# A change to a kernel

A Trainium2 kernel in raw Bass. Each change is traced through the code before it is run; then its result is given, and at the end why.

## The inputs

The reference program's inputs, by name, type and shape:

~~~text
L0_attn_u: float32 [8, 512, 128]
L0_attn_dt: float32 [64]
L0_attn_A: float32 [64]
L0_attn_Bmat: float32 [128, 64]
L0_attn_C: float32 [64, 128]
L0_attn_D: float32 [128]
L0_attn_norm_w: float32 [128]
L0_ffn_w_red: float32 [128, 16]
L0_ffn_wg: float32 [8, 16]
L0_ffn_W1: float32 [8, 128, 256]
L0_ffn_b1: float32 [8, 256]
L0_ffn_W2: float32 [8, 256, 128]
L0_ffn_b2: float32 [8, 128]
L0_c: float32 [8, 128]
L0_wmod: float32 [128, 768]
L1_attn_Wq: float32 [1024, 128]
L1_attn_Wk: float32 [1024, 128]
L1_attn_Wv: float32 [1024, 128]
L1_attn_Wlr: float32 [32, 128]
L1_attn_Wbeta: float32 [32, 128]
L1_attn_Wo: float32 [128, 1024]
L1_attn_W_in_init: float32 [1, 64, 16, 64]
L1_attn_W_out_init: float32 [1, 64, 16, 64]
L1_ffn_Wg: float32 [128, 8]
L1_ffn_W1: float32 [8, 128, 512]
L1_ffn_b1: float32 [8, 512]
L1_ffn_W2: float32 [8, 512, 128]
L1_ffn_b2: float32 [8, 128]
L1_c: float32 [8, 128]
L1_wmod: float32 [128, 768]
~~~

## The kernel

This version passes the check below. Parts that the changes do not touch are left out, as marked.

~~~python
from contextlib import ExitStack
import concourse.bass as bass
from concourse import mybir
ALU = mybir.AluOpType
ACT = mybir.ActivationFunctionType
AX_X = mybir.AxisListType.X
F32 = mybir.dt.float32
BF16 = mybir.dt.bfloat16
I32 = mybir.dt.int32
ds = bass.ds
P = 128
B, L, C = 8, 512, 128
BP = B // 2
CH = 64
NC = L // CH
T = BP * NC
TU = T - BP
W8 = NC * C
S = 64
# ... lines 20 to 23 left out
H, D = 16, 64
HP = H // 2
HD = H * D
# ... lines 27 to 51 left out
def program(nc, A):
    ctx = ExitStack()
    with ctx:
# ... lines 55 to 58 left out
        x_sb = sb("x_sb", [P, T * C])
        mod = [sb(f"mod{l}", [P, BP * 6 * C]) for l in range(2)]
        ident = sb("ident", [P, P])
        ones_f = sb("ones_f", [P, P])
        hT = sb("hT", [P, (T + 1) * P])
        w_qkv = sb("w_qkv", [P, 3 * HD])
        w_o = sb("w_o", [P, HP * C])
        small = sb("small", [P, 512])
        masks = sb("masks", [P, 4 * P], BF16)
        before, before_own, all_ones, own_ones = (masks[:, n * P:(n + 1) * P] for n in range(4))
# ... lines 69 to 76 left out
        sums, var, rstd = small[:, 0:T], small[:, 32:32 + T], small[:, 64:64 + T]
        ln_eps, rms_eps = small[:, 96:97], small[:, 97:98]
        dt2, a2, dts, decay = (small[:, 98 + n:99 + n] for n in range(4))
        dt_terms = small[:, 102:106]
        mod_cols = [small[:, 448 + 32 * l:480 + 32 * l] for l in range(2)]
        psum = ctx.enter_context(nc.psum_tensor("psum", [P, 4096], F32))
        ps = [psum[:, 1024 * i:1024 * (i + 1)] for i in (0, 2, 1, 3)]
        xc = view(0, T * C)
        xn = [[view(2048 * k + 1024 * u, W8) for u in range(2)] for k in range(2)]
        h_rows = [view(4096 + 1024 * u, W8) for u in range(2)]
        sq = view(6144, W8)
        rms, ups = ([view(7168 + 1024 * k + L * u, L) for u in range(2)] for k in range(2))
        stats = view(9216, 6 * T)
        xs = [view(9472 + 1024 * u, W8) for u in range(2)]
# ... lines 91 to 139 left out
        back1 = view(0, 2 * BP * W8)
        h_dram = [nc.dram_tensor(f"h_rows{f}", (B * L, C), F32, kind="Internal").ap() for f in range(2)]
        o_dram = nc.dram_tensor("o_rows", (TILES0 * P, C), F32, kind="Internal").ap()
        y_dram = nc.dram_tensor("y_rows", (P + 2 * B * L, C), F32, kind="Internal").ap()
        group_stats, group_mv, group_rstd, group_bias = (small[:, a:b] for a, b in ((0, 24), (24, 32), (32, 36), (36, 40)))
        qk = [view(2048 * u, 2048) for u in range(2)]
        th = [view(4096 + 1024 * u, 1024) for u in range(2)]
        vT = [view(6144 + 1024 * u, 1024) for u in range(2)]
        v_tok = [view(8192 + 1024 * u, 1024) for u in range(2)]
        p_tok, k_tok, g_tok = view(10240, 1024), view(11264, 1024), view(12288, 1024)
        oT, w_outT = view(13312, 1024), view(14336, 1024)
        zs_at, eye_at = 15360, 23488
        zs = [view(zs_at + 2048 * u, 2048) for u in range(2)]
        wd, lr = view(19456, 1024), view(20480, 1024)
        eye = view(eye_at, D)
        back = [view(21504 + 512 * u, BP * C) for u in range(2)]
        group_x, t_tok = view(22528, BP * C), view(23040, BP * 64)
        own_f, w_lb = view(23296, P), view(23424, 64)
        w_in = [view(23552 + 2048 * bp, 1024) for bp in range(BP)]
        w_out = [view(24576 + 2048 * bp, 1024) for bp in range(BP)]
# ... lines 160 to 166 stand in the diff
        wm_in = [sem(f"wm_in{l}") for l in range(2)]
        fr_measured, fr_var, fr_std, fr_rates, fr_normed, fr_normed_too, fr_turned, fr_hT = (
            [sem(f"fr_{n}{k}") for k in range(2)] for n in ("measured", "var", "std", "rates", "normed", "normed_too", "turned", "hT"))
        fr_back, fr_rows = sem("fr_back"), sem("fr_rows")
        consts_made, dve_step, pool_step = sem("consts_made"), sem("dve_step"), sem("pool_step")
        cond_tanh, cond_spread = sem("cond_tanh"), sem("cond_spread")
        mod_mm, mod_out, cols_set = sem("mod_mm"), sem("mod_out"), sem("cols_set")
        ln_scaled, h_ready = sem("ln_scaled"), sem("h_ready")
        a0_exp, a0_par, a0_sq, a0_up, a0_rms, a0_rec, a0_scaled, a0_scan, a0_spread, a0_y, a0_gates, a0_shifted, a0_added = (
            sem("a0_" + n) for n in ("exp", "par", "sq", "up", "rms", "rec", "scaled", "scan", "spread", "y", "gates", "shifted", "added"))
        a1_w, wlb_in = sem("a1_w"), sem("wlb_in")
        group_taken, group_measured, group_var, group_std, group_rated, group_normed, group_turned, group_hT, group_tok, group_tanh, group_summed, group_rates = (
            sem("group_" + n) for n in ("taken", "measured", "var", "std", "rated", "normed", "turned", "hT", "tok", "tanh", "summed", "rates"))
        own_set = sem("own_set")
        pe_z, pe_a, pe_vt, pe_kt, pe_pv, pe_pq, pe_pk, pe_pt, pe_ow, pe_wt, pe_gout, pe_y, pe_gin = (
            sem("pe_" + n) for n in ("z", "a", "vt", "kt", "pv", "pq", "pk", "pt", "ow", "wt", "gout", "y", "gin"))
        w_set, eye_set = sem("w_set"), sem("eye_set")
        z_maxed, z_added, pa_done, s_done, am_done = (sem(n) for n in ("z_maxed", "z_added", "pa_done", "s_done", "am_done"))
# ... lines 185 to 201 left out
        o_stored = [sem(f"o_stored{u}") for u in range(2)]
        back_in = [sem(f"back_in{u}") for u in range(2)]
        hot_made = sem("hot_made")
        out_sem = sem("out_sem")
        block = ctx.enter_context(nc.Block())
        def tiles(ap, i, n=NC):
            return ap[:, ds(i * (n * C), n * C)].rearrange("p (t c) -> p t c", c=C)
        def mod_of(l, bp, j):
            return mod[l][:, ds(bp * (6 * C) + j * C, C)]
        def over_tiles(ap, n=NC):
            return ap.unsqueeze(1).to_broadcast([P, n, C])
        def finish(eng, n):
            eng.drain().then_inc(phase_end, 1)
            eng.wait_ge(phase_end, 5 * n)
        def after(eng, sem, n):
            if n > 0:
                eng.wait_ge(sem, n)
        def tile_of(t):
# ... lines 220 to 225 stand in the diff
            four = eng.value_load(t_exp_i[0:1, ds(g, 1)], min_val=0, max_val=E ** GRP - 1)
            return [((four >> (3 * t)) & (E - 1)).with_bounds(min_val=0, max_val=E - 1) for t in range(GRP)]
        @block.sync
        def _(sp):
            col = lambda v: v.rearrange("(a b) -> a b", b=1)
            row = lambda v: v.rearrange("(a b) -> a b", a=1)
            def load_x(bp):
                for be in range(2):
                    sp.dma_start(x_sb[be * CH:(be + 1) * CH, bp * W8:(bp + 1) * W8].rearrange("p (t c) -> p t c", c=C),
                                 A["L0_attn_u"][2 * bp + be].rearrange("(t p) c -> p t c", p=CH)).then_inc(x_in[bp], 16)
            load_x(0)
            for l in range(2):
                sp.dma_start(ct[:, 8 * l:8 * l + 8], A[f"L{l}_cT"]).then_inc(c_in, 16)
            for be in range(2):
                half = slice(be * S, be * S + S)
                sp.dma_start(dt2[half], col(A["L0_attn_dt"])).then_inc(dt_in, 16)
                sp.dma_start(a2[half], col(A["L0_attn_A"])).then_inc(dt_in, 16)
            sp.dma_start(wm[0], A["L0_wmod"]).then_inc(wm_in[0], 16)
# ... lines 244 to 261 left out
            wo4 = A["L1_attn_WoT"].rearrange("(j e r d) c -> e r d j c", e=2, r=2, d=D)
            for q in range(2):
                for r in range(2):
                    sp.dma_start(w_o[r * D:(r + 1) * D, q * 512:(q + 1) * 512].rearrange("d (j c) -> d j c", c=C),
                                 wo4[q ^ r, r]).then_inc(a1_w, 16)
            def load_w_in(bp):
                for be in range(2):
                    half = slice(be * 512, be * 512 + 512)
                    for r in range(2):
                        sp.dma_start(w_in[bp][r * D:(r + 1) * D, half].rearrange("d (p c) -> d p c", c=D),
                                     A["W_inT"].rearrange("(p r) d c -> r d p c", r=2)[r]).then_inc(w_set, 16)
            def load_w_out(bp):
                for be in range(2):
                    half = slice(be * 512, be * 512 + 512)
                    for r in range(2):
                        for g in range(2):
                            for q in range(2):
                                sp.dma_start(w_out[bp][q * D:(q + 1) * D, half].rearrange("d (g j r c) -> d g r j c", g=2, r=2, c=D)[:, g, r],
# ... lines 280 to 307 left out
            for n in range(2 * BP):
                r0 = P + n * NC * P
                sp.dma_start(y_dram[r0:r0 + NC * P, :].rearrange("(t p) c -> p t c", p=P),
                             hT[:, T * P:(T + 1) * P].unsqueeze(1).to_broadcast([P, NC, C])).then_inc(y_zeroed, 16)
# ... lines 312 to 324 left out
            for bp in range(BP):
                for k in range(2):
                    r0 = P + k * B * L + bp * NC * P
                    sp.dma_start(back1[:, (2 * bp + k) * W8:(2 * bp + k + 1) * W8].rearrange("p (t c) -> p t c", c=C),
                                 y_dram[r0:r0 + NC * P, :].rearrange("(t p) c -> p t c", p=P)).then_inc(y_in[bp], 16)
            for b in range(B):
                bp, be = divmod(b, 2)
                sp.wait_ge(x_final, bp + 1)
                sp.dma_start(A["out"][b].rearrange("(t p) c -> p t c", p=CH),
                             x_sb[be * CH:(be + 1) * CH, bp * W8:(bp + 1) * W8].rearrange("p (t c) -> p t c", c=C)
                             ).then_inc(out_sem, 16)
            finish(sp, 7)
            sp.wait_ge(out_sem, 16 * B)
        @block.gpsimd
        def _(pool):
            chain = Chain(pool, pool_step)
            chain.link(pool.memset(ident[:, :], 0.0))
            chain.link(pool.memset(ones_f[:, :], 1.0))
            chain.link(pool.memset(ln_eps, LN_EPS))
            chain.link(pool.memset(rms_eps, RMS_EPS))
            chain.link(pool.memset(hT[:, T * P:(T + 1) * P], 0.0))
            chain.link(pool.affine_select(out=ident[:, :], in_=ident[:, :], compare_op=ALU.not_equal, fill=1.0, base=0,
# ... lines 347 to 351 left out
            chain.link(pool.memset(before_own[0:CH, CH:P], 0.0))
            chain.link(pool.memset(own_ones[0:CH, CH:P], 0.0))
            chain.link(pool.memset(own_ones[CH:P, 0:CH], 0.0))
# ... lines 355 to 361 left out
            chain.link(pool.memset(batch_bit[0:CH], 0.0))
            chain.link(pool.memset(batch_bit[CH:P], 1.0))
# ... lines 364 to 368 left out
            for k, bp in FRONT_NORMS:
                pool.wait_ge(fr_rates[k], bp + 1)
                after(pool, fr_turned[k], bp - 1)
                for t in range(ACT_TILES, NC):
                    n = bp * NC + t
                    last = pool.tensor_scalar(xn[k][bp % 2][:, t * C:(t + 1) * C], x_sb[:, n * C:(n + 1) * C],
# ... lines 375 to 379 left out
                    pool.wait_ge(ln_scaled, bp + 1)
                    pool.tensor_tensor(tiles(xc, bp), tiles(xc, bp), over_tiles(mod_of(l, bp, j)), ALU.add).then_inc(h_ready, 1)
            def rows_of(table, n):
                return bass.IndirectOffsetOnAxis(ap=table[:, n:n + 1], axis=0)
            def gather_back(n):
                c, bp = divmod(n, BP)
                after(pool, group_taken, c - 1)
                apart(pool)
                pool.indirect_dma_start(back[c % 2][:, bp * C:(bp + 1) * C], None, o_dram[:, :], rows_of(slot_i, bp * NC + c),
                                        bounds_check=TILES0 * P - 1, oob_is_err=False).then_inc(back_in[c % 2], 16)
            finish(pool, 2)
            for u in range(2):
                pool.wait_ge(h_stored[u], 32)
            for g in range(TILES0 // GRP):
                u = g % 2
                pool.wait_ge(x_turned, g + 1)
                apart(pool)
                for t in range(GRP):
# ... lines 398 to 407 stand in the diff
                w4 = w[t % BP].rearrange("r (b p c) -> r b p c", b=2, c=D)
                d4 = wd[:, tile_of(t) * 32:tile_of(t) * 32 + 32].rearrange("r (b k p) -> r k b p", b=2, k=2)[:, k]
                pool.tensor_tensor(w4, w4, d4.unsqueeze(3).to_broadcast([P, 2, HP, D]), ALU.mult).then_inc(done, 1)
            def decay_out(t):
                pool.wait_ge(pe_ow, t + 1)
                after(pool, wout_new, t - 3)
                decay(w_out, 1, t, wout_dec)
            def decay_in(t):
                pool.wait_ge(pe_z, 2 * t + 2)
                after(pool, win_new, t - 3)
                decay(w_in, 0, t, win_dec)
            def rate(x, k, t, done):
                x3 = x.rearrange("r (h d) -> r h d", d=D)
                pool.tensor_tensor(x3, x3, lr[:, tile_of(t) * 32 + k * H:tile_of(t) * 32 + k * H + H].unsqueeze(2).to_broadcast([P, H, D]),
                                   ALU.mult).then_inc(done, 1)
            def scale_v(t):
                pool.wait_ge(vtok_out, t + 1)
                pool.wait_ge(group_rates, t // BP + 1)
# ... lines 426 to 429 left out
            def normalise_p(t, k, done):
                pool.wait_ge(z_summed, t + 1)
                if t >= TU:
                    z3 = zs[t % 2][:, 0:1024].rearrange("r (h n) -> r h n", n=CH)
                    pool.tensor_tensor(z3, z3, z_rec[t % 2][:, 0:16].unsqueeze(2).to_broadcast([P, 16, CH]), ALU.mult).then_inc(done, 1)
# ... lines 435 to 437 left out
                pool.tensor_tensor(z4, z4, r3.unsqueeze(3).to_broadcast([P, 8, 2, CH]), ALU.mult).then_inc(done, 1)
# ... lines 439 to 441 left out
            def add_y(t):
                pool.wait_ge(y_scaled, t + 1)
                x = x_sb[:, tile_of(t) * C:(tile_of(t) + 1) * C]
# ... lines 445 to 468 left out
            def fetch_rows(e):
                apart(pool)
                for t in range(2):
                    pool.indirect_dma_start(gx1[e][:, t * C:(t + 1) * C], None, h_dram[1][:, :], rows_of(ids_i, e + E * t),
                                            bounds_check=B * L - 1, oob_is_err=False).then_inc(slots_in[e % AHEAD], 16)
            def scatter_rows(e):
                pool.wait_ge(o_ready, TILES0 + e + 1)
                apart(pool)
                for t in range(2):
                    pool.indirect_dma_start(y_dram[:, :], rows_of(ids_i, e + (2 * E + E * t)), o1_st[e][:, t * C:(t + 1) * C], None,
                                            bounds_check=P + 2 * B * L - 1, oob_is_err=False).then_inc(y_scattered[e % 2], 16)
# ... lines 480 to 489 left out
            with pool.Fori(0, BP) as bp:
                pool.wait_ge(y_sum, bp + 1)
                pool.tensor_tensor(tiles(x_sb, bp), tiles(x_sb, bp), tiles(back1, bp * 2), ALU.add).then_inc(x_final, 1)
            finish(pool, 7)
        @block.scalar
        def _(act):
            act.wait_ge(c_in, 32)
            act.activation(cth, ct, ACT.Tanh, scale=0.5).then_inc(cond_tanh, 1)
            act.wait_ge(dt_in, 64)
            act.activation(dt_terms[:, 0:1], dt2, ACT.Exp, scale=-1.0).then_inc(a0_exp, 1)
            act.wait_ge(a0_par, 1)
            act.activation(decay, dt_terms[:, 3:4], ACT.Exp, scale=-1.0).then_inc(a0_exp, 1)
            act.wait_ge(consts_made, 1)
            def root(k, bp):
                a, b = bp * NC, (bp + 1) * NC
                act.wait_ge(fr_var[k], bp + 1)
                act.activation(rstd[:, a:b], var[:, a:b], ACT.Sqrt, bias=ln_eps, scale=1.0 / C).then_inc(fr_std[k], 1)
            def norm(k, bp):
                act.wait_ge(fr_rates[k], bp + 1)
                after(act, fr_turned[k], bp - 1)
                for t in range(ACT_TILES):
                    n = bp * NC + t
                    last = act.activation(xn[k][bp % 2][:, t * C:(t + 1) * C], x_sb[:, n * C:(n + 1) * C], ACT.Identity,
                                          scale=rstd[:, n:n + 1], bias=sums[:, n:n + 1])
                last.then_inc(fr_normed[k], 1)
            def columns_out(l):
                act.wait_ge(mod_mm, 1 + (2 * BP + 1) * l)
                act.activation(mod_cols[l], ps[1][:, 0:32], ACT.Copy).then_inc(mod_out, 1)
# ... lines 518 to 521 left out
            def first_hT(bp):
                act.wait_ge(cols_set, 1)
                act.wait_ge(fr_turned[0], bp + 1)
                for be in range(2):
                    b = 2 * bp + be
                    last = act.activation(hT[:, bp * W8 + be * L:bp * W8 + (be + 1) * L], ps[bp % 2][:, be * L:(be + 1) * L], ACT.Identity,
                                          scale=mod_cols[0][:, b:b + 1], bias=mod_cols[0][:, B + b:B + b + 1])
                last.then_inc(fr_hT[0], 1)
                after(act, a0_up, bp)
                for be in range(2):
                    b = 2 * bp + be
                    last = act.activation(sq[:, be * L:(be + 1) * L], ps[bp % 2][:, be * L:(be + 1) * L], ACT.Square,
                                          scale=mod_cols[0][:, b:b + 1], bias=mod_cols[0][:, B + b:B + b + 1])
                last.then_inc(a0_sq, 1)
            def rms_root(bp):
                act.wait_ge(a0_up, bp + 1)
                after(act, a0_scaled, bp - 1)
                act.activation(rms[bp % 2], ps[2][:, L:2 * L], ACT.Sqrt, bias=rms_eps, scale=1.0 / C).then_inc(a0_rms, 1)
            def spread_states(bp):
# ... lines 541 to 543 left out
                for be in range(2):
                    half = slice(be * S, be * S + S)
                    last = act.activation(xs[u][half, :].rearrange("r (t e n) -> r t e n", e=2, n=CH)[:, :, be, :],
                                          states[u][half, :].rearrange("r (t n) -> r t n", n=CH), ACT.Copy)
                last.then_inc(a0_spread, 1)
            def second_hT(bp):
                act.wait_ge(fr_turned[1], bp + 1)
                for be in range(2):
                    b = 2 * bp + be
                    last = act.activation(hT[:, bp * W8:(bp + 1) * W8].rearrange("c (t e n) -> c e t n", e=2, n=CH)[:, be],
                                          ps[0][:, be * L:(be + 1) * L].rearrange("c (t n) -> c t n", n=CH), ACT.Identity,
                                          scale=mod_cols[0][:, 2 * B + b:2 * B + b + 1], bias=mod_cols[0][:, 3 * B + b:3 * B + b + 1])
# ... lines 556 to 574 left out
            act.activation(wg_n[0:E, 0:1], wg_t[0:E, 0:1], ACT.Sqrt).then_inc(gw, 1)
# ... lines 576 to 612 left out
            def normalise():
                act.wait_ge(fr_var[0], BP + 1)
                act.activation(rstd, var, ACT.Sqrt, bias=ln_eps, scale=1.0 / C).then_inc(fr_std[0], 1)
                act.wait_ge(fr_rates[0], BP + 1)
                with act.Fori(0, BP) as bp:
                    for t in range(ACT_TILES):
                        last = act.activation(xc[:, ds(bp * W8 + t * C, C)], x_sb[:, ds(bp * W8 + t * C, C)], ACT.Identity,
                                              scale=rstd[:, ds(bp * NC + t, 1)], bias=sums[:, ds(bp * NC + t, 1)])
                    last.then_inc(fr_normed[0], 1)
            def out_of_turn():
                with act.Fori(0, 2) as i:
                    for u in range(2):
                        bp = i * 2 + u
                        act.wait_ge(fr_turned[0], bp + (BP + 1))
                        act.activation(hT[:, ds(bp * W8, W8)], ps[u][:, :], ACT.Copy).then_inc(fr_hT[0], 1)
            with act.Fori(0, TILES0 // GRP // 2) as i:
                for u in range(2):
                    act.wait_ge(hb_ready, i * (2 * GRP) + (u + 1) * GRP)
                    act.activation(hb, hb, ACT.Gelu).then_inc(hg_ready, 1)
# ... lines 632 to 649 stand in the diff
                    last = act.activation(hT[:, at:at + CH], ps[1][:, 512 + b * CH:512 + (b + 1) * CH], ACT.Identity,
                                          scale=mod_cols[1][:, b:b + 1], bias=mod_cols[1][:, B + b:B + b + 1])
                last.then_inc(group_hT, 1)
            def group_tanh_of(c):
                act.wait_ge(group_tok, c + 1)
                after(act, group_summed, c)
                act.activation(t_tok, ps[1 if c else 0][:, 512:768], ACT.Tanh, scale=0.5).then_inc(group_tanh, 1)
            def v_out(t):
                act.wait_ge(pe_pv, t + 1)
                after(act, pe_a, t - 1)
                act.activation(vT[t % 2], ps[0], ACT.Copy).then_inc(vT_out, 1)
            def v_tok_out(t):
                act.wait_ge(pe_vt, t + 1)
                after(act, pe_gout, t - 1)
                act.activation(by_pairs(v_tok[t % 2]), by_halves(ps[1]), ACT.Copy).then_inc(vtok_out, 1)
            def q_tanh(t):
                act.wait_ge(pe_pq, t + 1)
                after(act, silu_q, t)
                act.activation(th[0], ps[1], ACT.Tanh, scale=0.5).then_inc(tanh_q, 1)
            def k_tanh(t):
                act.wait_ge(pe_pk, t + 1)
                after(act, silu_k, t)
                act.activation(th[1], ps[3], ACT.Tanh, scale=0.5).then_inc(tanh_k, 1)
            def exponentials(t, jh):
                z = zs[t % 2][:, jh * 1024:(jh + 1) * 1024]
                act.wait_ge(z_centered, 2 * t + jh + 1)
                act.activation(z, z, ACT.Exp, scale=0.5).then_inc(z_exp, 1 if t < TU else 2)
            def p_tok_out(t):
                act.wait_ge(pe_pt, t + 1)
                after(act, g_done, t)
                after(act, pe_gout, t)
                act.activation(by_pairs(p_tok), by_halves(ps[3]), ACT.Copy).then_inc(ptok_out, 1)
            def k_tok_out(t):
                act.wait_ge(pe_kt, t + 1)
                after(act, pe_gin, t)
                act.activation(by_pairs(k_tok), by_halves(ps[2]), ACT.Copy).then_inc(ktok_out, 1)
            def by_pairs(x):
                return x.rearrange("r (p k d) -> r k p d", k=2, d=D)
            def by_halves(x):
                return x.rearrange("r (k p d) -> r k p d", k=2, d=D)
            def w_outT_out(t):
                act.wait_ge(pe_wt, t + 1)
                after(act, pe_a, t)
                act.activation(w_outT, ps[2], ACT.Copy).then_inc(woutT_out, 1)
            def oT_of(t):
# ... lines 695 to 704 stand in the diff
                if i % 4 == 0 and i // 4 + 1 < NC:
                    group_hT_out(i // 4 + 1)
                if i % 4 == 1 and i // 4 + 1 < NC - 1:
                    group_tanh_of(i // 4 + 1)
                if 0 <= i < TU:
                    v_out(i)
                if 0 <= i < T:
                    exponentials(i, 0)
                if 0 <= i + 1 < T:
                    q_tanh(i + 1)
                if i == -1:
                    group_tanh_of(0)
                if 0 <= i - 1 < TU:
                    k_tok_out(i - 1)
                if 0 <= i < TU:
                    exponentials(i, 1)
                if 0 <= i + 1 < TU:
                    k_tanh(i + 1)
# ... lines 723 to 730 left out
                if i % 4 == 3 and i // 4 + 2 < NC:
                    group_norm(i // 4 + 2)
# ... lines 733 to 740 left out
            for e in range(E):
                act.wait_ge(h_mm, e + (TILES0 + 1))
                for j in range(4):
                    last = act.activation(hg1[e % 2][:, j * 256:(j + 1) * 256], ps[1 + e % 2][:, j * 256:(j + 1) * 256],
                                          ACT.Gelu_apprx_tanh, bias=b1t[:, e * 4 + j:e * 4 + j + 1])
                last.then_inc(hg_ready, 1)
            finish(act, 6)
            for bp in range(BP):
                act.wait_ge(y_in[bp], 32)
                for t in range(NC):
                    at = (2 * bp + 1) * W8 + t * C
                    last = act.activation(back1[:, at:at + C], back1[:, at:at + C], ACT.Copy,
                                          scale=wk[:, T + bp * NC + t:T + bp * NC + t + 1])
# ... lines 754 to 756 left out
        def _(dve):
            chain = Chain(dve, dve_step)
            def measure(k, bp):
# ... lines 760 to 764 left out
                for n in range(a, b):
                    last = dve.bn_stats(stats[:, 6 * n:6 * n + 6], x_sb[:, n * C:(n + 1) * C])
# ... lines 767 to 800 left out
            def add_d(bp):
                dve.wait_ge(fr_normed[0], bp + 1)
                dve.wait_ge(fr_normed_too[0], bp + 1)
                dve.tensor_tensor(tiles(x_sb, bp), tiles(x_sb, bp), over_tiles(d_gated[bp]), ALU.add).then_inc(a0_shifted, 1)
            def add_y0(bp):
                dve.wait_ge(a0_y, bp + 1)
                dve.wait_ge(a0_shifted, bp + 1)
                dve.tensor_tensor(tiles(x_sb, bp), tiles(x_sb, bp), ps[3][:, :].rearrange("p (t c) -> p t c", c=C), ALU.add
# ... lines 809 to 812 left out
            for l in range(2):
                dve.tensor_scalar(st[l].rearrange("k (b n) -> k b n", n=CH),
                                  cth[:, 8 * l:8 * l + 8].unsqueeze(2).to_broadcast([P, B, CH]), 0.5, None, ALU.mult
# ... lines 816 to 823 left out
            plus = mod_cols[0].rearrange("c (k s b) -> c k s b", k=2, s=2)[:, :, 0, :]
# ... lines 825 to 943 left out
            plus = mod_cols[1].rearrange("c (k s b) -> c k s b", k=2, s=2)[:, :, 0, :]
# ... lines 945 to 964 left out
                    dve.tensor_tensor(o_st[u][:, t * C:(t + 1) * C], ps[3][:, t * C:(t + 1) * C], b2a[:, ds(e * C, C)],
                                      ALU.add).then_inc(o_ready, 1)
            def rows_out(g):
                dve.wait_ge(x_turned, g + 3)
                dve.tensor_copy(xg, ps[0][:, 0:GRP * C]).then_inc(xg_ready, 1)
            last = TILES0 // GRP - 1
            rows_out(0)
            add_bias1(0)
            with dve.Fori(0, (last - 1) // 2) as i:
                for g, u, n in ((i * 2 + 1, 0, i), (i * 2 + 2, 1, i)):
                    rows_out(g)
                    turned_out(g - 1)
                    add_bias1(g)
                    add_bias2(g - 1, u, n)
            rows_out(last)
            turned_out(last - 1)
            add_bias1(last)
            add_bias2(last - 1, 0, last // 2)
# ... lines 983 to 988 stand in the diff
                of_tiles = score.rearrange("p (b t) -> p b t", t=NC)[:, :, c].unsqueeze(2).to_broadcast([P, BP, C])
                gates = mod[0][:, :].rearrange("p (b j c) -> p b j c", j=6, c=C)[:, :, GB, :]
                dve.wait_ge(back_in[c % 2], c // 2 * 64 + 64)
                chain.link(dve.tensor_tensor(b3, b3, of_tiles, ALU.mult))
                chain.link(dve.tensor_tensor(b3, b3, gates, ALU.mult))
                dve.tensor_tensor(x4[:, :, c, :], x4[:, :, c, :], b3, ALU.add).then_inc(group_taken, 1)
            def group_measure(c):
                dve.wait_ge(group_taken, c + 1)
                for bp in range(BP):
                    t = bp * NC + c
                    last = dve.bn_stats(group_stats[:, bp * 6:(bp + 1) * 6], x_sb[:, t * C:(t + 1) * C])
                last.then_inc(group_measured, 1)
                dve.wait_ge(group_measured, c + 1)
                for bp in range(BP):
                    last = dve.bn_aggr(group_mv[:, 2 * bp:2 * bp + 2], group_stats[:, bp * 6:(bp + 1) * 6])
                last.then_inc(group_var, 1)
            def group_rate(c):
                dve.wait_ge(group_std, c + 1)
                chain.link(dve.reciprocal(group_rstd, group_rstd))
                mv = group_mv.rearrange("p (b k) -> p b k", k=2)
                dve.scalar_tensor_tensor(group_bias, mv[:, :, 0], -1.0, group_rstd, ALU.mult, ALU.mult).then_inc(group_rated, 1)
            def group_rates_out(c):
                dve.wait_ge(group_summed, c + 1)
                sums_of = ps[1 if c else 0]
                dve.tensor_scalar(wd.rearrange("r (b t g) -> r b t g", b=BP, t=NC)[:, :, c, :],
                                  sums_of[:, 768:896].rearrange("r (b g) -> r b g", b=BP), BASE_WD * 0.5 / CH, BASE_WD * 0.5, ALU.mult, ALU.add)
                for k in range(2):
                    f = BASE_LR * (0.25, 0.5)[k]
                    last = dve.tensor_scalar(lr.rearrange("r (b t k h) -> r b t k h", b=BP, t=NC, k=2)[:, :, c, k, :],
                                             sums_of[:, 512:640].rearrange("r (b k h) -> r b k h", b=BP, k=2)[:, :, k, :],
                                             f / CH, f, ALU.mult, ALU.add)
                last.then_inc(group_rates, 1)
            h3 = lambda ap: ap.rearrange("r (h d) -> r h d", d=D)
# ... lines 1022 to 1033 left out
            def centre(t, jh):
# ... lines 1035 to 1037 left out
                dve.tensor_tensor(h3(zs[t % 2][:, jh * 1024:(jh + 1) * 1024]), h3(ps[2 + jh]),
                                  z_max[:, 16 * jh:16 * jh + 16].unsqueeze(2).to_broadcast([P, 16, CH]), ALU.subtract
# ... lines 1040 to 1055 left out
            def mean(t):
                dve.wait_ge(pa_done, t + 1)
                dve.tensor_reduce(s_sum, h3(g_tok), AX_X, ALU.add).then_inc(s_done, 1)
            def difference(t):
                dve.wait_ge(s_done, t + 1)
                dve.tensor_tensor(h3(g_tok), h3(ps[0]), s_sum.unsqueeze(2).to_broadcast([P, H, D]), ALU.subtract).then_inc(am_done, 1)
# ... lines 1062 to 1133 left out
            def layer_norm(l, j):
                with dve.Fori(0, BP) as bp:
                    for t in range(NC):
                        last = dve.bn_stats(stats[:, ds(bp * (NC * 6) + t * 6, 6)], x_sb[:, ds(bp * W8 + t * C, C)])
# ... lines 1138 to 1140 left out
                with dve.Fori(0, BP) as bp:
                    chain.enter(bp, 1)
                    for t in range(ACT_TILES, NC):
                        last = dve.tensor_scalar(xc[:, ds(bp * W8 + t * C, C)], x_sb[:, ds(bp * W8 + t * C, C)],
# ... lines 1145 to 1226 left out
            chain.link(dve.tensor_scalar(off3, in3, float(B * L), -float(B * L), ALU.is_ge, ALU.mult))
# ... lines 1228 to 1248 left out
            for bp in range(BP):
                dve.wait_ge(y_in[bp], 32)
                b3 = [back1[:, (2 * bp + k) * W8:(2 * bp + k + 1) * W8].rearrange("p (t c) -> p t c", c=C) for k in range(2)]
# ... lines 1252 to 1259 left out
        def _(pe):
            def rows_half(r):
                return slice(r * CH, r * CH + CH)
            def columns(l):
                pe.wait_ge(wm_in[l], 16)
                pe.wait_ge(cond_spread, l + 1)
                for k, j in enumerate((CA, SA, CB, SB)):
                    mm = pe.matmul(ps[1][:, k * B:(k + 1) * B], wm[l][:, j * C:(j + 1) * C],
                                   st[l].rearrange("k (b n) -> k b n", n=CH)[:, :, 0], start=True, stop=True)
# ... lines 1269 to 1274 left out
            def turn_rows(k, bp, out):
                pe.wait_ge(fr_normed[k], bp + 1)
                pe.wait_ge(fr_normed_too[k], bp + 1)
                for t in range(NC):
                    for be in range(2):
                        mm = pe.transpose(out[:, be * L + t * CH:be * L + (t + 1) * CH], xn[k][bp % 2][rows_half(be), t * C:(t + 1) * C],
                                          ident[rows_half(be), rows_half(be)])
                mm.then_inc(fr_turned[k], 1)
            def up_and_squares(bp):
# ... lines 1284 to 1286 left out
                for be in range(2):
                    pe.matmul(ps[2][be * S:(be + 1) * S, 0:L], nb, hT[:, bp * W8 + be * L:bp * W8 + (be + 1) * L], start=True, stop=True)
# ... lines 1289 to 1297 left out
            def back_and_gate(bp):
                pe.wait_ge(fr_hT[1], bp + 1)
                for t in range(NC):
                    at = (bp * NC + t) * P
                    for r in range(2):
                        mm = pe.transpose(ps[1][:, r * L + t * CH:r * L + (t + 1) * CH], hT[rows_half(r), at:at + P],
                                          ident[rows_half(r), rows_half(r)])
                mm.then_inc(fr_back, 1)
                for t in range(bp * NC, (bp + 1) * NC):
                    mm = pe.matmul(ps[2][:, L + t * E:L + (t + 1) * E], hT[:, t * P:(t + 1) * P], w_gate, start=True, stop=True)
# ... lines 1308 to 1324 left out
            pe.transpose(ps[3][0:16, 0:E], wg_n[0:E, :], ident[0:E, 0:E]).then_inc(gw, 1)
# ... lines 1326 to 1357 left out
            def turn(bp):
# ... lines 1359 to 1361 left out
                for t in range(NC):
                    mm = pe.transpose(ps[bp % 2][:, t * P:(t + 1) * P], xc[:, bp * W8 + t * C:bp * W8 + (t + 1) * C], ident[:, :])
                mm.then_inc(fr_turned[0], 1)
            def turn_and_gate(w):
                for bp in range(BP + 1):
                    if bp < BP:
                        turn(bp)
                    if bp:
                        pe.wait_ge(fr_hT[0], BP + bp)
                        for t in range((bp - 1) * NC, bp * NC):
                            mm = pe.matmul(ps[2][:, t * E:(t + 1) * E], hT[:, t * P:(t + 1) * P], w, start=True, stop=True)
# ... lines 1373 to 1393 left out
            def turn_x(g, u, n):
                pe.wait_ge(gathered[u], n * (16 * GRP) + 16 * GRP)
                for t in range(GRP):
                    mm = pe.transpose(ps[0][:, t * P:(t + 1) * P], gx[u][:, t * C:(t + 1) * C], ident[:, :])
# ... lines 1398 to 1404 left out
            def turn_hidden(g):
                pe.wait_ge(hg_ready, g + 1)
                for t in range(2 * GRP):
                    mm = pe.transpose(ps[2][:, t * P:(t + 1) * P], hb[:, t * P:(t + 1) * P], ident[:, :])
# ... lines 1409 to 1413 left out
                    for j in range(2):
                        mm = pe.matmul(ps[3][:, t * C:(t + 1) * C], hgT[:, (2 * t + j) * P:(2 * t + j + 1) * P],
                                       w2a[:, ds(e * F0 + j * C, C)], start=(j == 0), stop=(j == 1))
                    mm.then_inc(o_mm, 1)
            last = TILES0 // GRP - 1
            turn_x(0, 0, 0)
            first_product(0)
            with pe.Fori(0, (last - 1) // 2) as i:
                for g, u, n in ((i * 2 + 1, 1, i), (i * 2 + 2, 0, i + 1)):
                    turn_x(g, u, n)
                    turn_hidden(g - 1)
                    first_product(g)
                    second_product(g - 1)
            turn_x(last, 1, last // 2)
            turn_hidden(last - 1)
            first_product(last)
            second_product(last - 1)
            turn_hidden(last)
# ... lines 1432 to 1443 stand in the diff
                mm.then_inc(group_tok, 1)
            def group_sum(c):
                pe.wait_ge(group_tanh, c + 1)
                t3 = t_tok.rearrange("r (b g) -> r b g", b=BP)
                out = ps[1 if c else 0]
                pe.matmul(out[:, 512:640].rearrange("r (b g) -> r b g", b=BP), own_f, t3[:, :, 0:32], start=True, stop=True)
                for x in range(2):
                    for be in range(2):
                        mm = pe.matmul(out[half(x), 768:896].rearrange("r (b e g) -> r b e g", b=BP, e=2)[:, :, be, :],
                                       own_f[:, be * CH:(be + 1) * CH], t3[:, :, 32 + 16 * x:48 + 16 * x], start=True, stop=True)
                mm.then_inc(group_summed, 1)
            def project(t, j, bank, done):
                at = tile_of(t) * P
                for p in range(HP):
                    mm = pe.matmul(ps[bank][:, p * P:(p + 1) * P], w_qkv[:, j * HD + p * P:j * HD + (p + 1) * P], hT[:, at:at + P],
                                   start=True, stop=True)
                mm.then_inc(done, 1)
            def half(q):
                return slice(q * D, q * D + D)
            def col(*at):
# ... lines 1464 to 1466 left out
                return slice(n * D, n * D + D)
# ... lines 1468 to 1479 left out
            def turn_halves(out, of, at):
                for n in range(HP):
                    for r in range(2):
                        mm = pe.transpose(out[:, col((r, 2), (n, HP))], of[half(r), at(n):at(n) + P], eye[half(r), :])
                return mm
            def states_turn(t):
                for j in range(4):
                    for be in range(2):
                        for q in range(2):
                            at = (be * 8 + 2 * j) * D
                            mm = pe.transpose(ps[2][:, col((q, 2), (j, 4), (be, 2))], w_out[t % BP][half(q), at:at + P], eye[half(q), :])
                mm.then_inc(pe_wt, 1)
            def states_q(t):
                for j, e, be, r, q, p, s in pairs(range(4)):
                    at = s * 256 + be * D if t < TU else (4 * r + j) * 128 + be * D
                    mm = pe.matmul(ps[0][half(r), col((q, 2), (j, 4), (be, 2))], w_out[t % BP][half(q), col((be, 2), (j, 4), (r, 2))],
                                   zs[t % 2][half(q), at:at + D], start=True, stop=True)
# ... lines 1497 to 1529 left out
                    mm = pe.matmul(ps[0][half(be), col((r, 2), (j, 4), (q, 2))], vT[t % 2][half(r), col((p, HP), (be, 2))],
                                   w_outT[half(r), col((q, 2), (j, 4), (be, 2))], start=True, stop=True)
                mm.then_inc(pe_a, 1)
            def logits_of(t, jh):
                after(pe, win_new, t - 3)
                x4 = qk[t % 2].rearrange("r (k p b n) -> r k p b n", k=2, p=HP, b=2)
                for j, e, be, r, q, p, s in pairs((2 * jh, 2 * jh + 1)):
                    out = ps[2 + jh].rearrange("r (s k b n) -> r s k b n", s=4, k=2, b=2)[half(q), s % 4, :, be, :]
                    mm = pe.matmul(out, w_in[t % BP][half(r), col((be, 2), (p, HP))], x4[half(r), :, p, be, :], start=True, stop=True)
                mm.then_inc(pe_z, 1)
            def last_logits(t):
                after(pe, win_new, t - 3)
                for j, e, be, r, q, p, s in pairs(range(4)):
                    at = p * P + be * D
                    mm = pe.matmul(ps[2][half(q), col((r, 2), (j, 4), (be, 2))], w_in[t % BP][half(r), col((be, 2), (p, HP))],
                                   qk[t % 2][half(r), at:at + D], start=True, stop=True)
                mm.then_inc(pe_z, 2)
            pe.wait_ge(a1_w, 16 * 7)
            pe.wait_ge(w_set, 16 * 80)
# ... lines 1549 to 1555 stand in the diff
                    after(pe, vtok_out, min(i - 1, TU))
                    if i > TU + 1:
                        pe.wait_ge(silu_q, min(i, T))
                        pe.wait_ge(wout_new, min(i - 3, TU))
                        pe.wait_ge(y_scaled, i - 3)
                    y_of(i - 3)
                c = i // 4 + 1 if i % 4 and i // 4 + 1 < NC else 0
                if c and i < 3:
                    pe.wait_ge(silu_q, i)
                    after(pe, vtok_out, i - 1)
                if c and i % 4 == 1:
                    group_turn(c)
                if c and c < NC - 1 and i % 4 == 2:
                    group_tokens(c)
                if c and c < NC - 1 and i % 4 == 3:
                    group_sum(c)
                if 1 <= i <= TU:
                    after(pe, group_rates, 1 if i == 1 else 0)
                    after(pe, vT_out, i - 1 if i == 2 else 0)
                    after(pe, am_done, i - 2)
                    project(i - 1, 2, 0, pe_pv)
                if i < T:
                    after(pe, silu_q, i if i == 1 else 0)
# ... lines 1579 to 1592 stand in the diff
                    else:
                        pe.wait_ge(am_done, i - 2)
                    grad_in(i - 3)
                if 2 <= i < TU + 2:
                    pe.wait_ge(z_centered, 2 * i - 1)
                    k_turn(i - 2)
                if i < TU:
# ... lines 1600 to 1605 stand in the diff
                        pe.wait_ge(ktok_out, i - 1)
                    after(pe, wout_new, i - 5)
                    if i < TU + 2:
                        states_turn(i - 2)
                    pe.wait_ge(pq_norm, i - 1)
                    after(pe, vT_out, i if i == 2 else 0)
                    after(pe, win_new, min(i - 2, TU))
                    if i > TU + 2:
                        pe.wait_ge(oT_out, i - 2)
                    states_q(i - 2)
                if 3 <= i < TU + 3:
                    pe.wait_ge(silu_q, i + 1)
                    grad_out(i - 3)
                if 2 <= i < TU + 2:
                    if i < TU:
                        pe.wait_ge(silu_k, i + 1)
                    elif i == TU:
                        pe.wait_ge(z_centered, 2 * TU)
# ... lines 1624 to 1662 left out
            def turn_slots(e):
                pe.wait_ge(slots_in[e % AHEAD], e // AHEAD * 32 + 32)
                for t in range(2):
                    mm = pe.transpose(ps[0][:, t * P:(t + 1) * P], gx1[e][:, t * C:(t + 1) * C], ident[:, :])
# ... lines 1667 to 1715 left out
def kernel(**inputs):
# ... lines 1717 to 1723 left out
    A["out"] = nc.dram_tensor("out_x", (B, L, C), F32, kind="ExternalOutput").ap()
# ... lines 1725 to 1727 left out
~~~

## The check

Each version is built for the chip and then run in the instruction-level simulator with its race detector on. The run must end, and the outputs must be finite and agree with the reference within bounds. A version can fail by a data race, a semaphore race, a deadlock, NaN or inf, wrong values, a read of memory that it has not written, or a refusal by the build. The simulator fills memory that was never written with NaN and refuses most reads of bytes that still belong to an earlier tile.

## Change 1, to the kernel above

~~~diff
--- before.py
+++ after.py
@@ -160,7 +160,7 @@
         y_gated = small[:, 128:256]
         z_max = small[:, 256:288]
         z_sum, z_rec = ([small[:, 288 + 64 * k + 32 * u:320 + 64 * k + 32 * u] for u in range(2)] for k in range(2))
-        s_sum = small[:, 416:432]
+        s_sum, junk = small[:, 416:432], small[:, 432:433]
         phase_end, passed = sem("phase_end"), sem("passed")
         x_in = [sem(f"x_in{bp}") for bp in range(BP)]
         c_in, dt_in, a0_in = sem("c_in"), sem("dt_in"), sem("a0_in")
@@ -220,6 +220,8 @@
             return t % BP * NC + t // BP
         def slot(r, j):
             return 4 * (j // 2) + 2 * r + j % 2
+        def first_out(bp):
+            return ps[2 - bp // 2 * 2][:, bp % 2 * 512:bp % 2 * 512 + P]
         def apart(eng):
             eng.sem_inc(passed, 1)
         def experts_of(eng, g):
@@ -398,10 +400,7 @@
                     pool.indirect_dma_start(gx[u][:, t * C:(t + 1) * C], None, h_dram[0][:, :], rows_of(ids_i, g * GRP + t),
                                             bounds_check=B * L - 1, oob_is_err=False).then_inc(gathered[u], 16)
             finish(pool, 3)
-            pool.tensor_copy(eye[0:D, :], ident[0:D, 0:D])
-            pool.tensor_copy(eye[D:P, :], ident[D:P, D:P]).then_inc(eye_set, 1)
-            pool.wait_ge(eye_set, 1)
-            for n in range(12):
+            for n in range(3 * BP):
                 gather_back(n)
             pool.wait_ge(w_set, 16 * 80)
             def decay(w, k, t, done):
@@ -632,18 +631,18 @@
             finish(act, 3)
             def group_root(c):
                 act.wait_ge(group_var, c + 1)
-                after(act, group_normed, c)
+                after(act, group_normed, c - 1 + BP if c else 0)
                 act.activation(group_rstd, group_mv.rearrange("p (b k) -> p b k", k=2)[:, :, 1], ACT.Sqrt, bias=ln_eps).then_inc(group_std, 1)
             def group_norm(c):
                 act.wait_ge(group_rated, c + 1)
-                after(act, group_turned, c)
+                act.wait_ge(group_turned, c - 1 + BP)
                 for bp in range(BP):
                     t = bp * NC + c
                     last = act.activation(group_x[:, bp * C:(bp + 1) * C], x_sb[:, t * C:(t + 1) * C], ACT.Identity,
                                           scale=group_rstd[:, bp:bp + 1], bias=group_bias[:, bp:bp + 1])
                 last.then_inc(group_normed, 1)
             def group_hT_out(c):
-                act.wait_ge(group_turned, c + 1)
+                act.wait_ge(group_turned, c + BP)
                 for b in range(B):
                     bp, be = divmod(b, 2)
                     at = (bp * NC + c) * P + be * CH
@@ -695,10 +694,31 @@
                 act.wait_ge(pe_ow, t + 1)
                 after(act, pe_y, t)
                 act.activation(oT, ps[0], ACT.Copy).then_inc(oT_out, 1)
+            def first_norm(bp):
+                return act.activation(group_x[:, bp * C:(bp + 1) * C], x_sb[:, bp * W8:bp * W8 + C], ACT.Identity,
+                                      scale=group_rstd[:, bp:bp + 1], bias=group_bias[:, bp:bp + 1])
+            def first_hT_of(bp):
+                for be in range(2):
+                    b = 2 * bp + be
+                    last = act.activation(hT[:, bp * W8 + be * CH:bp * W8 + (be + 1) * CH], first_out(bp)[:, be * CH:(be + 1) * CH], ACT.Identity,
+                                          scale=mod_cols[1][:, b:b + 1], bias=mod_cols[1][:, B + b:B + b + 1])
+                return last
+            act.activation(junk, ln_eps, ACT.Sqrt)
             group_root(0)
-            group_norm(0)
+            act.wait_ge(group_rated, 1)
+            first_norm(0).then_inc(group_normed, 1)
+            first_norm(1).then_inc(group_normed, 1)
+            act.wait_ge(group_turned, 1)
+            first_hT_of(0).then_inc(group_hT, 1)
+            first_norm(2).then_inc(group_normed, 1)
+            first_norm(3).then_inc(group_normed, 1)
+            act.wait_ge(group_turned, 2)
+            first_hT_of(1)
             group_root(1)
-            group_hT_out(0)
+            act.wait_ge(group_turned, 3)
+            first_hT_of(2)
+            act.wait_ge(group_turned, 4)
+            first_hT_of(3).then_inc(group_hT, 1)
             for i in range(-1, T + 1):
                 if 0 <= i - 1 < TU:
                     v_tok_out(i - 1)
@@ -983,6 +1003,8 @@
             turned_out(last)
             add_bias2(last, 1, last // 2)
             finish(dve, 3)
+            dve.tensor_copy(eye[0:D, :], ident[0:D, 0:D])
+            dve.tensor_copy(eye[D:P, :], ident[D:P, D:P]).then_inc(eye_set, 1)
             x4 = x_sb[:, :].rearrange("p (b t c) -> p b t c", b=BP, t=NC)
             def group_take(c):
                 b3 = back[c % 2].rearrange("p (b c) -> p b c", c=C)
@@ -1432,12 +1454,12 @@
             second_product(last)
             finish(pe, 3)
             def group_turn(c):
-                pe.wait_ge(group_normed, c + 1)
+                pe.wait_ge(group_normed, c + BP)
                 for bp in range(BP):
                     mm = pe.transpose(ps[1][:, 512 + bp * P:512 + (bp + 1) * P], group_x[:, bp * C:(bp + 1) * C], ident[:, :])
                 mm.then_inc(group_turned, 1)
             def group_tokens(c):
-                pe.wait_ge(group_hT, c + 1)
+                pe.wait_ge(group_hT, c + 2)
                 for bp in range(BP):
                     at = (bp * NC + c) * P
                     mm = pe.matmul(ps[1 if c else 0][:, 512 + bp * 64:512 + (bp + 1) * 64], hT[:, at:at + P], w_lb, start=True, stop=True)
@@ -1549,7 +1571,11 @@
             pe.wait_ge(eye_set, 1)
             pe.wait_ge(wlb_in, 32)
             pe.wait_ge(own_set, 1)
-            group_turn(0)
+            def first_turn(bp):
+                return pe.transpose(first_out(bp), group_x[:, bp * C:(bp + 1) * C], ident[:, :])
+            for bp in range(2):
+                pe.wait_ge(group_normed, bp + 1)
+                first_turn(bp).then_inc(group_turned, 1)
             pe.wait_ge(group_hT, 1)
             for i in range(T + 3):
                 if i >= 3:
@@ -1579,14 +1605,17 @@
                     after(pe, vtok_out, i - 1 if i == 2 else 0)
                     after(pe, y_scaled, i - 2)
                     if c and i % 4 == 1:
-                        pe.wait_ge(group_hT, c + 1)
+                        pe.wait_ge(group_hT, c + 2)
                     if c and c < NC - 1 and i % 4 == 2:
                         pe.wait_ge(group_tanh, c + 1)
                     if c and c < NC - 1 and i % 4 == 3:
                         pe.wait_ge(group_rates, c + 1)
                     project(i, 0, 1, pe_pq)
                 if i == 0:
-                    group_tokens(0)
+                    pe.wait_ge(group_normed, 3)
+                    first_turn(2).then_inc(group_turned, 1)
+                    pe.wait_ge(group_normed, 4)
+                    first_turn(3).then_inc(group_turned, 1)
                 if 3 <= i < TU + 3:
                     if i <= TU:
                         pe.wait_ge(vT_out, i)
@@ -1600,6 +1629,7 @@
                     after(pe, z_centered, 2 * i)
                     project(i, 1, 3, pe_pk)
                 if i == 0:
+                    group_tokens(0)
                     group_sum(0)
                 if 2 <= i < T + 2:
                     if i < TU + 2:
~~~

### Trace

1. The hunks, in order.
   - `s_sum, junk`: a new slice `small[:, 432:433]`.
   - `first_out(bp)`: new PSUM slices in `ps[2]` and `ps[0]`.
   - Pool: loses both `eye` copies and `wait_ge(eye_set, 1)`; the loop is `range(3 * BP)`.
   - ACT group helpers: thresholds on `group_normed` and `group_turned` shift by BP-1.
   - ACT prologue: a Sqrt into `junk`, then per-bp `first_norm` and `first_hT_of`, with `group_root(1)` between them.
   - DVE: gains the `eye` copies.
   - PE helpers: `group_turn` waits `c + BP`, `group_tokens` waits `c + 2`.
   - PE prologue: turns for bp 0 and 1.
   - PE loop at i=0: turns for bp 2 and 3 after the Q projection; `group_tokens(0)` moves after the K projection; the `group_hT` wait becomes `c + 2`.

2. Constants: BP=4, NC=8, T=32, TU=28, W8=1024. `3 * BP` is 12, as before. `ps` takes 1024-column blocks in the order (0,2,1,3), so ps[0] is banks 0-1, ps[1] banks 4-5, ps[2] banks 2-3, ps[3] banks 6-7.

3. Does `junk` hit a live slice? `z_rec` ends at 288+64+32+32 = 416, `s_sum` ends at 432, and `mod_cols[0]` starts at 448. Among the printed slices, 432 is free. Some definitions (lines 69 to 76 and 91 to 139) are left out; nothing printed claims that column. The input `ln_eps` is column 96, memset by Pool in the first phase; the group slices use 0:40, so it survives. An ACT Sqrt from one [P,1] SBUF slice to another is legal, and no printed line reads `junk`.

4. `eye` on DVE. The copies follow `finish(dve, 3)`, where each of five engines drains and waits for 15, so the earlier owners of columns 23488 to 23552 are finished. `ident` was built long before. Each copy has one SBUF input, starting at partition 0 or 64, the same quadrant as its output. The increment rides on the second copy; the Trainium skill's PSUM page calls the VectorE queue strict FIFO, and PE waits `eye_set` 1 before any printed use. Did Pool need its removed wait? Its next work is `gather_back`, which writes `back` (21504 to 22528) and reads `o_dram` and `slot_i`, never `eye`. The barrier orders those against the earlier phase.

5. `group_normed` counts. Four `first_norm` calls give 1 to 4; `group_norm(1)` gives 5, `group_norm(7)` gives 11. `group_turn(c)` waits c+4: 5 for c=1, 11 for c=7. `group_root(1)` waits 1-1+4 = 4, so all four reads of `group_rstd` are over before it is overwritten. `group_bias` is rewritten by DVE `group_rate(1)` after `group_std` 2, which follows that root. For c=7, `group_root` waits 10, meaning `group_norm(6)` is done.

6. `group_turned` counts. The four first turns give 1 to 4, `group_turn(1)` gives 5. `group_norm(1)` waits 4, so `group_x` is rewritten only after every first transpose has read it; `group_norm(7)` waits 10, after turn 6. `group_hT_out(1)` waits 5, `group_hT_out(7)` waits 11. The old `after` became an unconditional wait, but c is at least 1 there.

7. `group_hT` counts. `first_hT_of(0)` gives 1, `first_hT_of(3)` gives 2, `group_hT_out(1)` gives 3. PE waits: 1 before the loop, 2 in `group_tokens(0)`, 3 for c=1 both in the tokens and before `project(1, 0, 1, pe_pq)`. Only ACT increments it, in order, so no other increment can meet these waits early.

8. Is data ready when only `group_hT` is 1? At i=0 the projections read `tile_of(0)` = 0, hT columns 0:128, exactly what `first_hT_of(0)` writes. Meanwhile ACT writes columns from 1024, 2048 and 3072, so they are disjoint. Tile 8 (t=1) is read at i=1, after `group_tokens(0)` has waited for 2 on the same PE queue.

9. Banks. `first_out(0)` is psum 1024:1152, bank 2; (1) is 1536:1664, bank 3; (2) is 0:128, bank 0; (3) is 512:640, bank 1. ACT reads bank 2 after `group_turned` 1 while PE may write bank 3; it reads bank 0 after 3 while PE may write bank 1. The PSUM page faults only a shared bank and quadrant. PE's intervening projections use ps[1] and ps[3], banks 4-7. DVE or ACT readers of those products are in banks 4-7 as well.

10. Who next overwrites the first_out banks?
    - Bank 1: `group_tokens(0)` writes `ps[0][:, 512:768]`, after `group_hT` 2, hence after ACT's read of `first_out(3)`.
    - Bank 0: `project(0, 2, 0, pe_pv)` at i=1, later on PE, also after `group_rates` 1 for DVE's reads of bank 1.
    - Banks 2-3: the logits. Their call sits in the left-out tail; the printed pre-token part of i=0 writes no ps[2], so anything in the tail follows the wait for 2.

11. Can the prologue lock? ACT: norms 0 and 1, wait turned 1, hT 0, norms 2 and 3, wait turned 2, hT 1, root(1), wait turned 3 and 4. PE: wait normed 1, turn 0, wait normed 2, turn 1, wait hT 1, Q projection, wait normed 3 and 4, turns 2 and 3, K projection, tokens. ACT supplies normed 3 and 4 needing only turned 1. At i=0 the Q projection's `after` counts are zero or negative, so no loop work of ACT is needed. `group_root(1)` needs `group_var` 2; the parent too placed it before the first `group_hT` increment, so DVE already had to produce it without any projection. Then ACT's loop at i=-1 meets `pe_pq` 1, already issued, then `group_tanh_of(0)`, and `pe_pk` comes ahead of the tokens. `group_sum(0)` waits `group_tanh` 1, which follows `q_tanh(0)`: no cycle.

12. Values. `first_norm` reads `x_sb` at bp·1024, equal to t·C for t=bp·8. `first_hT_of` writes bp·1024 + be·64, equal to the old `at`. The scale columns `b` and `B + b` are unchanged. `group_turn(0)`, `group_norm(0)` and `group_hT_out(0)` have no remaining printed call: the loop calls start at c=1.

13. Weighing. The riskiest new access is PE's reuse of bank 1 by `group_tokens(0)` after `first_out(3)`; `pe.wait_ge(group_hT, c + 2)` closes it. All printed thresholds agree with the new counts. What remains is unseen waits in left-out lines and a hidden owner of column 432. A pass is forecast.

Verdict before the run: it passes the check (chance of passing: 88 in 100).

### Result

The version passed the check. It also gave the right result on a Trainium2 chip.

## Why change 1 passed

A near version failed with a data race:

~~~text
PsumBankConflict: PSUM bank conflict (core 0): Activation READ(psum) and the earlier PE WRITE(psum) both use PSUM bank 2, partitions 0-31, and nothing orders them: the earlier instruction is PE instruction #574 and engine Activation is only synchronized with PE instructions through #573.
Prior Instruction I-6880 :  PE Matmult wait:S[group_normed]>=2 out=[dt.float32@psum_set+1152:[[4096, 128], [1, 128]]] in=[dt.float32@ident_set:[[128, 128], [1, 128]], dt.float32@arena_set+22656:[[31744, 128], [1, 128]]] start_tensor_calc=True stop_tensor_calc=True is_transpose=True tile_size=(128, 128) tile_position=(0, 0)  update:S[group_turned]++1
[cut]
~~~

From that version to this one:

~~~diff
--- before.py
+++ after.py
@@ -221,4 +221,6 @@
         def slot(r, j):
             return 4 * (j // 2) + 2 * r + j % 2
+        def first_out(bp):
+            return ps[2 - bp // 2 * 2][:, bp % 2 * 512:bp % 2 * 512 + P]
         def apart(eng):
             eng.sem_inc(passed, 1)
@@ -630,5 +632,5 @@
             def group_root(c):
                 act.wait_ge(group_var, c + 1)
-                after(act, group_normed, c)
+                after(act, group_normed, c - 1 + BP if c else 0)
                 act.activation(group_rstd, group_mv.rearrange("p (b k) -> p b k", k=2)[:, :, 1], ACT.Sqrt, bias=ln_eps).then_inc(group_std, 1)
             def group_norm(c):
@@ -699,5 +701,5 @@
                 for be in range(2):
                     b = 2 * bp + be
-                    last = act.activation(hT[:, bp * W8 + be * CH:bp * W8 + (be + 1) * CH], ps[2][:, b * CH:(b + 1) * CH], ACT.Identity,
+                    last = act.activation(hT[:, bp * W8 + be * CH:bp * W8 + (be + 1) * CH], first_out(bp)[:, be * CH:(be + 1) * CH], ACT.Identity,
                                           scale=mod_cols[1][:, b:b + 1], bias=mod_cols[1][:, B + b:B + b + 1])
                 return last
@@ -1571,5 +1573,5 @@
             pe.wait_ge(own_set, 1)
             def first_turn(bp):
-                return pe.transpose(ps[2][:, bp * P:(bp + 1) * P], group_x[:, bp * C:(bp + 1) * C], ident[:, :])
+                return pe.transpose(first_out(bp), group_x[:, bp * C:(bp + 1) * C], ident[:, :])
             for bp in range(2):
                 pe.wait_ge(group_normed, bp + 1)
~~~

The overlap of ACT's copies with PE's transposes is where it could most easily break. ACT reads the first turn after `act.wait_ge(group_turned, 1)`, while PE needs only `group_normed` 2 to issue the second. That wait cannot order the second turn, so the two must use different banks.

`return ps[2 - bp // 2 * 2][:, bp % 2 * 512:bp % 2 * 512 + P]` ensures this: offsets 1024, 1536, 0 and 512 lie in banks 2, 3, 0 and 1.

The near version used `ps[2][:, bp * P:(bp + 1) * P]`, so all four turns lay in bank 2. Its message names the PE transpose at psum+1152, which is 1024+128, reading arena 22656, which is 22528+128: bp=1, waiting `S[group_normed]>=2`. ACT was synchronized only through #573, and this was #574. The ACT partner has no id in the message; it is likely the read in `first_hT_of(0)`.

Columns 0:128 and 128:256 are disjoint, yet they conflict. The rule, in the message and in the Trainium skill's PSUM page, goes by bank and 32-partition quadrant, not by address.

Reuse of the banks is closed too: `group_tokens(0)` waits `group_hT` 2, after ACT's last first copy. The `group_root` edit bears on `group_rstd`, and no run isolates it. The near version on a chip: not run.

The trace in hindsight. The forecast was right. Step 9 decided it: ACT reading bank 2 after `group_turned` 1 "while PE may write bank 3" is exactly the overlap that fails in the near version, where both are in bank 2. Steps 5 to 7 and 11, on counts and order, recount correctly. 

Step 13 picked the reuse of bank 1 as riskiest; that risk is real and closed, but the near run points at step 9.

Step 3 (owner of column 432) and step 10 (logits call in the unseen tail) rested on left-out lines. The simulator pass shows no fault from either in that run, and the chip run gave the right result.

To carry over. When one PE-to-ACT hand-off over PSUM is split into several so that the copies overlap later transposes, check that each transpose issued beyond the awaited count lies in another bank than the one being read; disjoint columns of one bank do not suffice.
